# A change to a kernel

A Trainium2 kernel in raw Bass. Each change is traced through the code before it is run; then its result is given, and at the end why.

## The inputs

From the reference program:

~~~python
kernel_name = 'mk_xattn_seq_d1_seqx_r4_661fa9'
~~~

The reference program's inputs, by name, type and shape:

~~~text
x: float32 [32, 256, 256]
ctx_768: float32 [32, 256, 192]
L0_xattn_Wq1: float32 [256, 1024]
L0_xattn_Wk1: float32 [256, 1024]
L0_xattn_Wv1: float32 [256, 1024]
L0_xattn_Wo1: float32 [1024, 256]
L0_xattn_bo1: float32 [256]
L0_xattn_Wq2: float32 [256, 1024]
L0_xattn_Wk2: float32 [192, 1024]
L0_xattn_Wv2: float32 [192, 1024]
L0_xattn_Wo2: float32 [1024, 256]
L0_xattn_bo2: float32 [256]
L0_xattn_Wp: float32 [256, 2048]
L0_xattn_bp: float32 [2048]
L0_xattn_W2: float32 [1024, 256]
L0_xattn_b2: float32 [256]
L0_xattn_g1: float32 [256]
L0_xattn_be1: float32 [256]
L0_xattn_g2: float32 [256]
L0_xattn_be2: float32 [256]
L0_xattn_g3: float32 [256]
L0_xattn_be3: float32 [256]
~~~

## The kernel

This version passes the check below. Parts that the changes do not touch are left out, as marked.

~~~python
from contextlib import ExitStack
import concourse.bass as bass
from concourse import mybir
F32 = mybir.dt.float32
F32R = mybir.dt.float32r
ALU = mybir.AluOpType
ACT = mybir.ActivationFunctionType
AX_X = mybir.AxisListType.X
P = 128
DIM = 256
KT = DIM // P
SEQ = 256
TT = SEQ // P
HEADS = 16
DHEAD = 64
INNER = HEADS * DHEAD
PAIRS = HEADS // 2
CTX = 192
FF = 4 * DIM
EPS = 1e-5
SCALE = DHEAD ** -0.5
OWN = (slice(0, DHEAD), slice(DHEAD, P))
OTHER = OWN[::-1]
RING = 4
SCORES, TRANSPOSED, WEIGHTED, PROJECTED = 1, 3, 4, 5
V_PARTS = ((0, (0,)), (0, (1,)), (1, (0,)), (1, (1,)), (2, (0, 1)), (3, (0,)), (3, (1,)))
V_READY = (2, 4, 5, 7)
V_COLS = INNER // 4
FIRST, LOOP, LAST, DRAIN = range(4)
def counts(c):
    return not isinstance(c, int) or c > 0
def sequences(nc, eng, n, step):
    for p in range(PAIRS):
        step(0, p, FIRST)
    with nc.Fori(1, n - 1, engines=[eng.engine], hint_back_edge=True) as b:
        for p in range(PAIRS):
            step(b, p, LOOP)
    for p in range(PAIRS):
        step(n - 1, p, LAST)
    for p in range(PROJECTED):
        step(n, p, DRAIN)
def alive(part, p, lag):
    return p >= lag if part == FIRST else p < lag if part == DRAIN else True
def make_identity(nc, pool, ident, made):
    pool.memset(ident[:], 0.0).then_inc(made, 1)
    pool.wait_ge(made, 1)
    pool.affine_select(out=ident[:], in_=ident[:], compare_op=ALU.not_equal, fill=1.0, base=0,
                       pattern=[[-1, P]], channel_multiplier=1).then_inc(made, 1)
WEIGHTS = ("wq", "wk", "wv", "wo")
W_COLS = KT * INNER
class AttentionWeights:
    def __init__(self, buffer, loaded, sources, prefetched):
        self.buffer, self.loaded, self.prefetched = buffer, loaded, prefetched
        self.sources = dict(zip(WEIGHTS, sources))
    def raw(self, w):
        i = WEIGHTS.index(w)
        return self.buffer[:, i * W_COLS:(i + 1) * W_COLS]
    def count(self, w):
        return 48 if self.sources[w].shape[0] == CTX else 16
    def load(self, sp):
        for w, src in self.sources.items():
            dst = self.raw(w)
            if src.shape[0] == CTX:
                sp.dma_start(dst[:, 0:INNER], src[0:P, :]).then_inc(self.loaded[w], 16)
                sp.dma_start(dst[0:CTX - P, INNER:], src[P:CTX, :]).then_inc(self.loaded[w], 16)
                sp.dma_start(dst[CTX - P:P, INNER:], src[P:CTX, :]).then_inc(self.loaded[w], 16)
            else:
                sp.dma_start(dst.rearrange("p (k n) -> p k n", n=src.shape[1]),
                             src.rearrange("(k p) n -> p k n", p=P)).then_inc(self.loaded[w], 16)
class FeedForwardWeights:
    def __init__(self, buffer, loaded, wp, w2):
        self.loaded, self.wp, self.w2 = loaded, wp, w2
        self.raw_wp = buffer[:, 0:2 * W_COLS].rearrange("p (k n) -> p k n", k=KT)
        self.raw_w2 = buffer[:, 2 * W_COLS:3 * W_COLS].rearrange("p (k n) -> p k n", n=DIM)
    def load(self, sp):
        sp.dma_start(self.raw_wp, self.wp.rearrange("(k p) n -> p k n", p=P)).then_inc(self.loaded["wp"], 16)
        sp.dma_start(self.raw_w2, self.w2.rearrange("(k p) n -> p k n", p=P)).then_inc(self.loaded["w2"], 16)
def attention(nc, tag, x_in, ctx_in, x_out, weights, bo, gamma, beta, prefetch):
    n = x_in.shape[0]
    cross = ctx_in is not None
    with ExitStack() as es:
        def sb(name, shape, dt):
            return es.enter_context(nc.sbuf_tensor(tag + name, shape, dt))
        def bank(name, banks=1):
            return es.enter_context(nc.psum_tensor(tag + name, [P, banks * 512], F32))
        def sem(name):
            return es.enter_context(nc.semaphore(tag + name))
        w_hi = {w: sb("hi_" + w, [P, W_COLS], F32R) for w in WEIGHTS}
        w_lo = {w: sb("lo_" + w, [P, W_COLS], F32R) for w in WEIGHTS}
        by_k = {w: (w_hi[w][:].rearrange("p (k n) -> p k n", k=KT), w_lo[w][:].rearrange("p (k n) -> p k n", k=KT))
                for w in ("wq", "wk", "wv")}
        wo_hi = w_hi["wo"][:].rearrange("p (k n) -> p k n", k=PAIRS)
        wo_lo = w_lo["wo"][:].rearrange("p (k n) -> p k n", k=PAIRS)
        gamma_c = sb("gamma", [P, KT], F32)
        beta_c = sb("beta", [P, KT], F32)
# ... lines 96 to 106 left out
        rstd = sb("rstd", [P, TT], F32)
        h_t = sb("h_t", [P, KT, SEQ], F32)
        h_hi = sb("h_hi", [P, KT, SEQ], F32R)
        h_lo = sb("h_lo", [P, KT, SEQ], F32R)
        if cross:
            ct = sb("ct", [P, TT, DIM], F32)
            c_t = sb("c_t", [P, KT, SEQ], F32)
            c_hi = sb("c_hi", [P, KT, SEQ], F32R)
            c_lo = sb("c_lo", [P, SEQ], F32R)
        q_cat = sb("q_cat", [P, 2, 2, SEQ], F32R)
        k_cat = sb("k_cat", [P, 2, 2, SEQ], F32R)
# ... lines 118 to 141 left out
        ctx_loaded = sem("ctx_loaded")
        y_stored = sem("y_stored")
        xres_ready = sem("xres_ready")
        stats_ready = sem("stats_ready")
        meanvar_ready = sem("meanvar_ready")
        var_ready = sem("var_ready")
        rstd_ready = sem("rstd_ready")
        xnorm_ready = sem("xnorm_ready")
        h_transposed = sem("h_transposed")
        h_t_ready = sem("h_t_ready")
        h_hi_ready = sem("h_hi_ready")
        h_ready = sem("h_ready")
        c_transposed = sem("c_transposed")
        c_t_ready = sem("c_t_ready")
        c_hi_ready = sem("c_hi_ready")
        c_ready = sem("c_ready")
        qk_done = sem("qk_done")
        qk_hi_ready = sem("qk_hi_ready")
        qk_lo_ready = sem("qk_lo_ready")
        qk_ready = sem("qk_ready")
        v_done = sem("v_done")
        v_ready = sem("v_ready")
        scores_done = sem("scores_done")
        max_ready = sem("max_ready")
        neg_max_ready = sem("neg_max_ready")
        exps_done = sem("exps_done")
        inv_ready = sem("inv_ready")
        probs_ready = sem("probs_ready")
        probs_transposed = sem("probs_transposed")
        probs_t_ready = sem("probs_t_ready")
        pv_done = sem("pv_done")
        o_hi_ready = sem("o_hi_ready")
        o_ready = sem("o_ready")
        wo_done = sem("wo_done")
        y_added = sem("y_added")
        def rows(seq):
            return seq.rearrange("(t p) d -> p t d", p=P)
        block = es.enter_context(nc.Block())
        @block.sync
        def _(sp):
            def load_context(b):
                c = rows(ctx_in[b])
                sp.dma_start(ct[:, :, 0:CTX], c).then_inc(ctx_loaded, 16)
                sp.dma_start(ct[:, :, CTX:DIM], c[:, :, P:CTX]).then_inc(ctx_loaded, 16)
            sp.dma_start(xt[:], rows(x_in[0])).then_inc(x_loaded, 16)
            if cross:
                load_context(0)
            if not weights.prefetched:
                weights.load(sp)
            def load_next(b):
                sp.wait_ge(xnorm_ready, b)
                sp.dma_start(xt[:], rows(x_in[b])).then_inc(x_loaded, 16)
                if cross:
                    sp.wait_ge(c_transposed, b)
                    load_context(b)
            def load_residual(b):
                if counts(c := b):
                    sp.wait_ge(y_added, c)
                sp.dma_start(xres[:], rows(x_in[b])).then_inc(residual_loaded, 16)
            def store(b):
                sp.wait_ge(y_added, b + 1)
                sp.dma_start(rows(x_out[b]), yout[:]).then_inc(y_stored, 16)
            load_residual(0)
            load_next(1)
            prefetch(sp)
            with sp.Fori(1, n - 1) as b:
                load_next(b + 1)
                store(b - 1)
                load_residual(b)
            store(n - 2)
            load_residual(n - 1)
            store(n - 1)
            sp.wait_ge(y_stored, 16 * n)
        @block.gpsimd
        def _(pool):
            make_identity(nc, pool, ident, ident_made)
            pool.memset(minus_half[:], -0.5).then_inc(half_made, 1)
            pool.wait_ge(half_made, 1)
            def norm_power(b):
                pool.wait_ge(var_ready, b + 1)
                if counts(c := b):
                    pool.wait_ge(xnorm_ready, c)
                pool.tensor_tensor(rstd[:], var_eps[:], minus_half[:], ALU.pow).then_inc(rstd_ready, 1)
            def low_h(b):
                pool.wait_ge(h_hi_ready, b + 1)
                pool.tensor_tensor(h_lo[:], h_t[:], h_hi[:].bitcast(F32), ALU.subtract).then_inc(h_ready, 1)
            def residual(b):
                if counts(c := 16 * b):
                    pool.wait_ge(y_stored, c)
                pool.wait_ge(residual_loaded, 16 * (b + 1))
                bias = bo_row[:].unsqueeze(1).to_broadcast([P, TT, DIM])
                pool.tensor_tensor(xres[:], xres[:], bias, ALU.add).then_inc(xres_ready, 1)
            def step(b, p, part):
                g = PAIRS * b + p
                if part in (FIRST, LOOP) and p == 3:
                    norm_power(b + 1)
                if part in (FIRST, LOOP) and p == 7:
                    low_h(b + 1)
                if part != DRAIN and p == 6:
                    residual(b)
                if alive(part, p, SCORES):
                    s = g - SCORES
                    slot = (p - SCORES) % RING
                    for h in range(2):
                        pool.wait_ge(inv_ready, 2 * s + h + 1)
                        scale = row_inv[:, slot, TT * h:TT * h + TT].unsqueeze(2).to_broadcast([P, TT, SEQ])
                        pool.tensor_tensor(probs[:, slot, h], probs[:, slot, h], scale,
                                           ALU.mult).then_inc(probs_ready, 1)
            norm_power(0)
            low_h(0)
            pool.wait_ge(consts_loaded, 48)
            sequences(nc, pool, n, step)
        @block.scalar
        def _(act):
            with nc.allow_non_contiguous_dma(reason="columns of 128 scales"):
                act.dma_start(gamma_c[:], gamma.rearrange("(k p) -> p k", p=P)).then_inc(consts_loaded, 16)
                act.dma_start(beta_c[:], beta.rearrange("(k p) -> p k", p=P)).then_inc(consts_loaded, 16)
            act.dma_start(bo_row[:], bo.partition_broadcast(P)).then_inc(consts_loaded, 16)
            def weight_high(w):
                act.wait_ge(weights.loaded[w], weights.count(w))
                act.activation(w_hi[w][:], weights.raw(w), ACT.Copy).then_inc(w_hi_ready, 1)
            def exps(s, slot, h):
                act.wait_ge(neg_max_ready, 2 * s + h + 1)
                if counts(c := 2 * (s - RING + 1)):
                    act.wait_ge(probs_transposed, c)
                for t in range(TT):
                    i = TT * h + t
                    last = act.activation(probs[:, slot, h, t], scores[:, h, t], ACT.Exp, bias=neg_max[:, i:i + 1],
                                          scale=SCALE, accum_out=row_sum[:, slot, i:i + 1])
                last.then_inc(exps_done, 1)
            def scale_shift(b):
                act.wait_ge(h_transposed, b + 1)
                if counts(c := b):
                    act.wait_ge(h_ready, c)
                for k in range(KT):
                    last = act.activation(h_t[:, k], ps_misc[:, k * SEQ:(k + 1) * SEQ], ACT.Identity,
                                          bias=beta_c[:, k:k + 1], scale=gamma_c[:, k:k + 1])
                last.then_inc(h_t_ready, 1)
            def copy_v(b, p):
                quarter, tiles = V_PARTS[p]
                act.wait_ge(v_done, len(V_PARTS) * b + p + 1)
                if counts(c := PAIRS * (b - 1) + 2 * quarter + 2):
                    act.wait_ge(pv_done, c)
                act.activation(v[:, tiles[0]:tiles[-1] + 1, quarter * V_COLS:(quarter + 1) * V_COLS],
                               ps_misc[:, 0:len(tiles) * V_COLS].rearrange("p (t n) -> p t n", n=V_COLS),
                               ACT.Copy).then_inc(v_ready, 1)
            def step(b, p, part):
                g = PAIRS * b + p
                if part != DRAIN:
                    slot = p % 2
                    act.wait_ge(qk_done, g + 1)
                    if counts(c := 2 * (g - 1)):
                        act.wait_ge(scores_done, c)
                    act.activation(k_hi[:, slot], ps_qk[:, SEQ:2 * SEQ], ACT.Copy)
                    for h in range(2):
                        last = act.activation(q_cat[OWN[h], slot, h], ps_qk[OWN[h], 0:SEQ], ACT.Copy)
                    last.then_inc(qk_hi_ready, 1)
                if alive(part, p, SCORES):
                    for h in range(2):
                        exps(g - SCORES, (p - SCORES) % RING, h)
                if part != DRAIN and p < len(V_PARTS):
                    copy_v(b, p)
                if alive(part, p, TRANSPOSED):
                    s = g - TRANSPOSED
                    slot = (p - TRANSPOSED) % 2
                    for h in range(2):
                        act.wait_ge(probs_transposed, 2 * s + h + 1)
                        if counts(c := s - 1):
                            act.wait_ge(pv_done, c)
                        act.activation(probs_t[:, slot, h].rearrange("p t q -> p (t q)"), ps_pt[h][:],
                                       ACT.Copy).then_inc(probs_t_ready, 1)
                if alive(part, p, WEIGHTED):
                    slot = (p - WEIGHTED) % 2
                    act.wait_ge(pv_done, g - WEIGHTED + 1)
                    if counts(c := g - WEIGHTED - 1):
                        act.wait_ge(wo_done, c)
                    act.activation(o_hi[:, slot], ps_o[:, 0:SEQ], ACT.Copy).then_inc(o_hi_ready, 1)
                if part in (FIRST, LOOP) and p == 6:
                    scale_shift(b + 1)
            weight_high("wq")
            weight_high("wk")
            act.wait_ge(consts_loaded, 48)
            scale_shift(0)
            weight_high("wv")
            weight_high("wo")
            sequences(nc, act, n, step)
        @block.vector
        def _(dve):
            def norm_stats(b):
                dve.wait_ge(x_loaded, 16 * (b + 1))
                for t in range(TT):
                    nc.vector.bn_stats(stats[:, t], xt[:, t]).then_inc(stats_ready, 1)
                dve.wait_ge(stats_ready, TT * (b + 1))
                nc.vector.memset(pause[:], 0.0)
                for t in range(TT):
                    nc.vector.bn_aggr(meanvar[:, t], stats[:, t]).then_inc(meanvar_ready, 1)
                dve.wait_ge(meanvar_ready, TT * (b + 1))
                nc.vector.tensor_scalar(var_eps[:], meanvar[:, :, 1], EPS, None, ALU.add).then_inc(var_ready, 1)
            def norm_apply(b):
                dve.wait_ge(rstd_ready, b + 1)
                if counts(c := b):
                    dve.wait_ge(h_transposed, c)
                for t in range(TT):
                    last = nc.vector.tensor_scalar(xnorm[:, t], xt[:, t], meanvar[:, t, 0:1], rstd[:, t:t + 1],
                                                   ALU.subtract, ALU.mult)
                last.then_inc(xnorm_ready, 1)
            def context_copy(b):
                dve.wait_ge(c_transposed, b + 1)
                nc.vector.tensor_copy(c_t[:].rearrange("p k q -> p (k q)"), ps_misc[:]).then_inc(c_t_ready, 1)
            def high_h(b):
                dve.wait_ge(h_t_ready, b + 1)
                if counts(c := PAIRS * b):
                    dve.wait_ge(qk_done, c)
                if counts(c := len(V_PARTS) * b):
                    dve.wait_ge(v_done, c)
                nc.vector.tensor_copy(h_hi[:], h_t[:]).then_inc(h_hi_ready, 1)
            def high_context(b):
                dve.wait_ge(c_t_ready, b + 1)
                if counts(c := PAIRS * b):
                    dve.wait_ge(qk_done, c)
                if counts(c := len(V_PARTS) * b):
                    dve.wait_ge(v_done, c)
                nc.vector.tensor_copy(c_hi[:], c_t[:]).then_inc(c_hi_ready, 1)
            def low_context(b):
                dve.wait_ge(c_hi_ready, b + 1)
                nc.vector.tensor_tensor(c_lo[:], c_t[:, 0], c_hi[:, 0].bitcast(F32), ALU.subtract).then_inc(c_ready, 1)
                nc.vector.tensor_tensor(c_hi[64:P, 1], c_t[64:P, 1], c_hi[64:P, 1].bitcast(F32),
                                        ALU.subtract).then_inc(c_ready, 1)
            norm_stats(0)
            norm_apply(0)
            for i, w in enumerate(WEIGHTS):
                if w == "wv":
                    if cross:
                        context_copy(0)
                        high_context(0)
                        low_context(0)
                    high_h(0)
                dve.wait_ge(w_hi_ready, i + 1)
                nc.vector.tensor_tensor(w_lo[w][:], weights.raw(w), w_hi[w][:].bitcast(F32),
                                        ALU.subtract).then_inc(w_ready, 1)
            def extras(b, p, part):
                if p == PROJECTED - 1 and part != FIRST:
                    dve.wait_ge(wo_done, PAIRS * b)
                    dve.wait_ge(xres_ready, b)
                    nc.vector.tensor_tensor(yout[:].rearrange("p t d -> p (t d)"), ps_y[:],
                                            xres[:].rearrange("p t d -> p (t d)"), ALU.add).then_inc(y_added, 1)
                if part in (FIRST, LOOP):
                    if p == 2:
                        norm_stats(b + 1)
                    if p == 3:
                        norm_apply(b + 1)
                    if p == 5 and cross:
                        context_copy(b + 1)
            def low_parts(g, p):
                slot = p % 2
                dve.wait_ge(qk_hi_ready, g + 1)
                if counts(c := 2 * (g - 1)):
                    dve.wait_ge(scores_done, c)
                for h in range(2):
                    nc.vector.tensor_tensor(k_cat[OWN[h], slot, h], ps_qk[OWN[h], SEQ:2 * SEQ],
                                            k_hi[OWN[h], slot].bitcast(F32), ALU.subtract)
                    last = nc.vector.tensor_tensor(q_cat[OTHER[h], slot, h], ps_qk[OWN[h], 0:SEQ],
                                                   q_cat[OWN[h], slot, h].bitcast(F32), ALU.subtract)
                last.then_inc(qk_lo_ready, 1)
            def other_rows(p):
                slot = p % 2
                for h in range(2):
                    last = nc.vector.tensor_copy(k_cat[OTHER[h], slot, h], k_hi[OWN[h], slot].bitcast(F32))
                last.then_inc(qk_ready, 1)
            def inverse(s, slot, h):
                dve.wait_ge(exps_done, 2 * s + h + 1)
                nc.vector.reciprocal(row_inv[:, slot, TT * h:TT * h + TT],
                                     row_sum[:, slot, TT * h:TT * h + TT]).then_inc(inv_ready, 1)
            def step(b, p, part):
                g = PAIRS * b + p
                s = g - SCORES
                if alive(part, p, PROJECTED):
                    slot = (p - PROJECTED) % 2
                    dve.wait_ge(o_hi_ready, g - PROJECTED + 1)
                    if counts(c := g - PROJECTED - 1):
                        dve.wait_ge(wo_done, c)
                    nc.vector.tensor_tensor(o_lo[:, slot], ps_o[:, 0:SEQ], o_hi[:, slot].bitcast(F32),
                                            ALU.subtract).then_inc(o_ready, 1)
                if part in (FIRST, LOOP) and p == 7:
                    high_h(b + 1)
                    if cross:
                        high_context(b + 1)
                if alive(part, p, SCORES):
                    for h in range(2):
                        r = slice(TT * h, TT * h + TT)
                        dve.wait_ge(scores_done, 2 * s + h + 1)
                        nc.vector.tensor_reduce(row_max[:, r], scores[:, h], AX_X, ALU.max).then_inc(max_ready, 1)
                        dve.wait_ge(max_ready, 2 * s + h + 1)
                        nc.vector.tensor_scalar(neg_max[:, r], row_max[:, r], -SCALE, None,
                                                ALU.mult).then_inc(neg_max_ready, 1)
                if part in (FIRST, LOOP) and p == 7 and cross:
                    low_context(b + 1)
                if part != DRAIN:
                    low_parts(g, p)
                if alive(part, p, SCORES):
                    inverse(s, (p - SCORES) % RING, 0)
                if part != DRAIN:
                    other_rows(p)
                if alive(part, p, SCORES):
                    inverse(s, (p - SCORES) % RING, 1)
                extras(b, p, part)
            sequences(nc, dve, n, step)
        @block.tensor
        def _(pe):
            def terms(source_h, w):
                hi, lo = by_k[w]
                if source_h:
                    for k in range(KT):
                        yield h_hi[:, k], hi[:, k]
                        yield h_lo[:, k], hi[:, k]
                        yield h_hi[:, k], lo[:, k]
                else:
                    yield c_hi[:, 0], hi[:, 0]
                    yield c_lo[:], hi[:, 0]
                    yield c_hi[:, 0], lo[:, 0]
                    yield c_hi[:, 1], hi[:, 1]
                    yield c_hi[:, 1], lo[:, 1]
            def project_pair(out, p, source_h, w):
                passes = list(terms(source_h, w))
                for i, (a, m) in enumerate(passes):
                    last = nc.tensor.matmul(out, m[:, p * P:(p + 1) * P], a, start=i == 0, stop=i == len(passes) - 1)
                return last
            def project_v(b, p, part):
                quarter, tiles = V_PARTS[p]
                if counts(c := len(V_PARTS) * b + p):
                    pe.wait_ge(v_ready, c)
                if cross and part in (FIRST, LOOP) and p == 6:
                    pe.wait_ge(c_t_ready, b + 2)
                if part == FIRST and p == 0:
                    pe.wait_ge(w_ready, 3)
                passes = list(terms(not cross, "wv"))
                for i, t in enumerate(tiles):
                    for j, (a, m) in enumerate(passes):
                        last = nc.tensor.matmul(ps_misc[:, i * V_COLS:(i + 1) * V_COLS], a[:, t * P:(t + 1) * P],
                                                m[:, quarter * V_COLS:(quarter + 1) * V_COLS],
                                                start=j == 0, stop=j == len(passes) - 1)
                last.then_inc(v_done, 1)
            def transposes(src, done):
                for k in range(KT):
                    for t in range(TT):
                        last = nc.tensor.transpose(ps_misc[:, k * SEQ + t * P:k * SEQ + (t + 1) * P],
                                                   src[:, t, k * P:(k + 1) * P], ident[:])
                last.then_inc(done, 1)
            def transpose_h(b):
                pe.wait_ge(xnorm_ready, b + 1)
                if counts(c := len(V_PARTS) * b):
                    pe.wait_ge(v_ready, c)
                if cross:
                    pe.wait_ge(c_t_ready, b + 1)
                transposes(xnorm, h_transposed)
            def transpose_context(b):
                pe.wait_ge(ctx_loaded, 32 * (b + 1))
                if counts(c := len(V_PARTS) * b - 1):
                    pe.wait_ge(v_ready, c)
                transposes(ct, c_transposed)
            def step(b, p, part):
                g = PAIRS * b + p
                if part != DRAIN:
                    pe.wait_ge(h_ready, b + 1)
                    if cross:
                        pe.wait_ge(c_ready, 2 * (b + 1))
                    if counts(c := g):
                        pe.wait_ge(qk_lo_ready, c)
                    project_pair(ps_qk[:, 0:SEQ], p, True, "wq")
                    project_pair(ps_qk[:, SEQ:2 * SEQ], p, not cross, "wk").then_inc(qk_done, 1)
                if alive(part, p, SCORES):
                    s = g - SCORES
                    slot = (p - SCORES) % 2
                    pe.wait_ge(qk_ready, s + 1)
                    for h in range(2):
                        if counts(c := 2 * (s - 1) + h + 1):
                            pe.wait_ge(exps_done, c)
                        for t in range(TT):
                            nc.tensor.matmul(scores[:, h, t], q_cat[OWN[h], slot, h, t * P:(t + 1) * P],
                                             k_hi[OWN[h], slot], start=t == 0, stop=False, skip_group_check=True)
                        for t in range(TT):
                            last = nc.tensor.matmul(scores[:, h, t], q_cat[:, slot, h, t * P:(t + 1) * P],
                                                    k_cat[:, slot, h], start=False, stop=t == TT - 1,
                                                    skip_group_check=True)
                        last.then_inc(scores_done, 1)
                if part != DRAIN and p < len(V_PARTS):
                    project_v(b, p, part)
                if alive(part, p, TRANSPOSED):
                    s = g - TRANSPOSED
                    slot = (p - TRANSPOSED) % RING
                    for h in range(2):
                        pe.wait_ge(probs_ready, 2 * s + h + 1)
                        if counts(c := 2 * (s - 1) + h + 1):
                            pe.wait_ge(probs_t_ready, c)
                        for k in range(TT):
                            for t in range(TT):
                                last = nc.tensor.transpose(ps_pt[h][:, k * SEQ + t * P:k * SEQ + (t + 1) * P],
                                                           probs[:, slot, h, t, k * P:(k + 1) * P], ident[:])
                        last.then_inc(probs_transposed, 1)
                if alive(part, p, WEIGHTED):
                    s = g - WEIGHTED
                    q = (p - WEIGHTED) % PAIRS
                    seq = b if p >= WEIGHTED else b - 1
                    pe.wait_ge(v_ready, len(V_PARTS) * seq + V_READY[q // 2])
                    if counts(c := s):
                        pe.wait_ge(o_ready, c)
                    if counts(c := 2 * s + 2):
                        pe.wait_ge(probs_t_ready, c)
                    for k in range(TT):
                        for h in range(2):
                            c = (2 * q + h) * DHEAD
                            last = nc.tensor.matmul(
                                ps_o[DHEAD * h:DHEAD * (h + 1), 0:SEQ],
                                v[:, k, c:c + DHEAD], probs_t[:, q % 2, h, k], start=k == 0, stop=k == TT - 1)
                    last.then_inc(pv_done, 1)
                if alive(part, p, PROJECTED):
                    s = g - PROJECTED
                    q = (p - PROJECTED) % PAIRS
                    pe.wait_ge(o_ready, s + 1)
                    if part == FIRST and q == 0:
                        pe.wait_ge(w_ready, 4)
                    if q == 0:
                        if counts(c := b):
                            pe.wait_ge(y_added, c)
                    for t in range(TT):
                        for i, (a, m) in enumerate(((o_hi, wo_hi), (o_lo, wo_hi), (o_hi, wo_lo))):
                            last = nc.tensor.matmul(ps_y[:, t * DIM:(t + 1) * DIM], a[:, q % 2, t * P:(t + 1) * P],
                                                    m[:, q], start=q == 0 and t == 0 and i == 0,
                                                    stop=q == PAIRS - 1 and t == TT - 1 and i == 2,
                                                    skip_group_check=True)
                    last.then_inc(wo_done, 1)
                if part in (FIRST, LOOP):
                    if p == 5 and cross:
                        transpose_context(b + 1)
                    if p == 6:
                        transpose_h(b + 1)
            pe.wait_ge(ident_made, 2)
            if cross:
                transpose_context(0)
            transpose_h(0)
            pe.wait_ge(w_ready, 2)
            sequences(nc, pe, n, step)
GROUP = 2
GT = GROUP * TT
GTOK = GROUP * SEQ
HT = FF // P
WP_PARTS = (slice(FF, FF + 512), slice(0, 512), slice(FF + 512, 2 * FF), slice(512, FF))
DOWN = 2
def feed_forward(nc, tag, x_in, x_out, weights, bp, b2, gamma, beta):
    n = x_in.shape[0] // GROUP
    with ExitStack() as es:
        def sb(name, shape, dt):
            return es.enter_context(nc.sbuf_tensor(tag + name, shape, dt))
        def bank(name, banks=1):
            return es.enter_context(nc.psum_tensor(tag + name, [P, banks * 512], F32))
        def sem(name):
            return es.enter_context(nc.semaphore(tag + name))
# ... lines 599 to 616 left out
        rstd = sb("rstd", [P, GT], F32)
        h_t = sb("h_t", [P, KT, GTOK], F32)
        h_hi = sb("h_hi", [P, 2, KT, GTOK], F32R)
        h_lo = sb("h_lo", [P, 2, KT, GTOK], F32R)
        gelu = sb("gelu", [P, 2, GTOK], F32)
# ... lines 622 to 641 left out
        h_transposed = sem("h_transposed")
        h_t_ready = sem("h_t_ready")
        h_hi_ready = sem("h_hi_ready")
        h_ready = sem("h_ready")
        gate_done = sem("gate_done")
        a_done = sem("a_done")
# ... lines 648 to 655 left out
        def rows(group):
            return group.rearrange("(t p) d -> p t d", p=P)
        def groups(eng, step):
            for j in range(HT):
                step(0, 0, j, FIRST)
            with nc.Fori(1, n - 1, 2, engines=[eng.engine], hint_back_edge=True) as b:
                for j in range(HT):
                    step(b, 1, j, LOOP)
                for j in range(HT):
                    step(b + 1, 0, j, LOOP)
            for j in range(HT):
                step(n - 1, 1, j, LAST)
            for j in range(DOWN):
                step(n, 0, j, DRAIN)
# ... lines 670 to 672 left out
            def load(b, parity):
                if counts(c := b - 1):
                    sp.wait_ge(xnorm_ready, c)
                    sp.wait_ge(xres_ready, c)
                sp.dma_start(xt[:, parity], rows(x_in[b])).then_inc(x_loaded[parity], 16)
            def store(b):
                sp.wait_ge(y_added, 2 * (b + 1))
                sp.dma_start(rows(x_out[b]), yout[:]).then_inc(y_stored, 16)
# ... lines 681 to 698 left out
            def norm_power(b):
                pool.wait_ge(var_ready, b + 1)
                if counts(c := b):
                    pool.wait_ge(xnorm_ready, c)
                pool.tensor_tensor(rstd[:], var_eps[:], minus_half[:], ALU.pow).then_inc(rstd_ready, 1)
            def residual(b, parity):
                pool.wait_ge(x_loaded[parity], 8 * (b - parity) + 16)
                if counts(c := 2 * b):
                    pool.wait_ge(y_added, c)
                if counts(c := 16 * b):
                    pool.wait_ge(y_stored, c)
                bias = b2_row[:].unsqueeze(1).to_broadcast([P, GT, DIM])
                pool.tensor_tensor(xres[:], xt[:, parity], bias, ALU.add).then_inc(xres_ready, 1)
# ... lines 712 to 721 left out
        def _(act):
# ... lines 723 to 728 left out
            for cols in WP_PARTS:
                act.activation(wp_hi[:, :, cols], weights.raw_wp[:, :, cols], ACT.Copy).then_inc(w_hi_ready, 1)
            act.wait_ge(weights.loaded["w2"], 16)
            act.activation(w2_hi[:], weights.raw_w2, ACT.Copy).then_inc(w_hi_ready, 1)
            act.wait_ge(consts_loaded, 64)
            def step(b, parity, j, part):
# ... lines 735 to 744 left out
                if counts(c := i - 1):
                    act.wait_ge(down_done, c)
                act.activation(u_hi[:, slot], gated[:, slot], ACT.Copy).then_inc(u_hi_ready, 1)
            groups(act, step)
        @block.vector
        def _(dve):
            def norm_stats(b, parity):
                dve.wait_ge(x_loaded[parity], 8 * (b - parity) + 16)
                for t in range(GT):
                    nc.vector.bn_stats(stats[:, t], xt[:, parity, t]).then_inc(stats_ready, 1)
                dve.wait_ge(stats_ready, GT * (b + 1))
                nc.vector.memset(pause[:], 0.0)
                for t in range(GT):
                    nc.vector.bn_aggr(meanvar[:, t], stats[:, t]).then_inc(meanvar_ready, 1)
                dve.wait_ge(meanvar_ready, GT * (b + 1))
                nc.vector.tensor_scalar(var_eps[:], meanvar[:, :, 1], EPS, None, ALU.add).then_inc(var_ready, 1)
            def norm_apply(b, parity):
                dve.wait_ge(rstd_ready, b + 1)
                if counts(c := b):
                    dve.wait_ge(h_transposed, c)
                for t in range(GT):
                    last = nc.vector.tensor_scalar(xnorm[:, t], xt[:, parity, t], meanvar[:, t, 0:1], rstd[:, t:t + 1],
                                                   ALU.subtract, ALU.mult)
                last.then_inc(xnorm_ready, 1)
            def scale_shift(b):
                dve.wait_ge(h_transposed, b + 1)
                for k in range(KT):
                    last = nc.vector.tensor_scalar(h_t[:, k], ps_ht[:, k * GTOK:(k + 1) * GTOK], gamma_c[:, k:k + 1],
                                                   beta_c[:, k:k + 1], ALU.mult, ALU.add)
                last.then_inc(h_t_ready, 1)
            def split_h(b, parity):
                dve.wait_ge(h_t_ready, b + 1)
                if counts(c := HT * (b - 1)):
                    dve.wait_ge(a_done, c)
                nc.vector.tensor_copy(h_hi[:, parity], h_t[:]).then_inc(h_hi_ready, 1)
                dve.wait_ge(h_hi_ready, b + 1)
                nc.vector.tensor_tensor(h_lo[:, parity], h_t[:], h_hi[:, parity].bitcast(F32),
                                        ALU.subtract).then_inc(h_ready, 1)
            norm_stats(0, 0)
            norm_apply(0, 0)
# ... lines 785 to 787 left out
            for i, cols in enumerate(WP_PARTS):
                dve.wait_ge(w_hi_ready, i + 1)
                nc.vector.tensor_tensor(wp_lo[:, :, cols], weights.raw_wp[:, :, cols], wp_hi[:, :, cols].bitcast(F32),
                                        ALU.subtract).then_inc(w_ready, 1)
            dve.wait_ge(w_hi_ready, len(WP_PARTS) + 1)
            nc.vector.tensor_tensor(w2_lo[:], weights.raw_w2, w2_hi[:].bitcast(F32), ALU.subtract).then_inc(w_ready, 1)
            def step(b, parity, j, part):
                i = HT * b + j
                slot = j % 2
                if part != DRAIN:
# ... lines 798 to 801 left out
                    nc.vector.scalar_tensor_tensor(gated[:, slot], ps_a[slot][:], bp_c[:, j:j + 1], gelu[:, slot],
                                                   ALU.add, ALU.mult).then_inc(gated_ready, 1)
                if j == DOWN - 1 and part != FIRST:
                    dve.wait_ge(down_done, HT * b)
                    dve.wait_ge(xres_ready, b)
# ... lines 807 to 812 left out
                if part != DRAIN:
# ... lines 814 to 816 left out
                    nc.vector.tensor_tensor(u_lo[:, slot], gated[:, slot], u_hi[:, slot].bitcast(F32),
                                            ALU.subtract).then_inc(u_ready, 1)
                if part in (FIRST, LOOP):
                    if j == 2:
                        norm_stats(b + 1, 1 - parity)
# ... lines 822 to 829 left out
        def _(pe):
            def transpose_h(b):
                pe.wait_ge(xnorm_ready, b + 1)
                if counts(c := b):
                    pe.wait_ge(h_t_ready, c)
                for k in range(KT):
                    for t in range(GT):
                        last = nc.tensor.transpose(ps_ht[:, k * GTOK + t * P:k * GTOK + (t + 1) * P],
                                                   xnorm[:, t, k * P:(k + 1) * P], ident[:])
                last.then_inc(h_transposed, 1)
            def up(out, column, parity, done):
                passes = [t for k in range(KT) for t in ((wp_hi, h_hi, k), (wp_hi, h_lo, k), (wp_lo, h_hi, k))]
                for i, (w, h, k) in enumerate(passes):
                    last = nc.tensor.matmul(out, w[:, k, column:column + P], h[:, parity, k], start=i == 0, stop=i == 5)
                last.then_inc(done, 1)
            def step(b, parity, j, part):
                i = HT * b + j
                slot = j % 2
                if part != DRAIN:
                    pe.wait_ge(h_ready, b + 1)
                    if part == FIRST and j % 4 == 0:
                        pe.wait_ge(w_ready, 2 * (j // 4 + 1))
                    if counts(c := i - 1):
# ... lines 853 to 857 left out
                if alive(part, j, DOWN):
                    q = (j - DOWN) % HT
                    pe.wait_ge(u_ready, i - DOWN + 1)
                    if part == FIRST and q == 0:
                        pe.wait_ge(w_ready, len(WP_PARTS) + 1)
                    if q == 0:
                        if counts(c := 2 * b):
                            pe.wait_ge(y_added, c)
                    for t in range(GT):
                        for s, (a, m) in enumerate(((u_hi, w2_hi), (u_lo, w2_hi), (u_hi, w2_lo))):
                            last = nc.tensor.matmul(ps_y[:, t * DIM:(t + 1) * DIM], a[:, q % 2, t * P:(t + 1) * P],
                                                    m[:, q], start=q == 0 and t % 2 == 0 and s == 0,
                                                    stop=q == HT - 1 and t % 2 == 1 and s == 2,
                                                    skip_group_check=True)
                    last.then_inc(down_done, 1)
                if part in (FIRST, LOOP) and j == 4:
                    transpose_h(b + 1)
            pe.wait_ge(ident_made, 2)
            transpose_h(0)
            groups(pe, step)
_W = "L0_xattn_"
_INS = ["x", "ctx_768"] + [_W + w for w in (
    "Wq1", "Wk1", "Wv1", "Wo1", "bo1", "Wq2", "Wk2", "Wv2", "Wo2", "bo2", "Wp", "bp", "W2", "b2",
    "g1", "be1", "g2", "be2", "g3", "be3")]
def block_program(nc, a, out):
    x1 = nc.dram_tensor("after_self_attention", a["x"].shape, F32).ap()
    x2 = nc.dram_tensor("after_cross_attention", a["x"].shape, F32).ap()
    w = {k[len(_W):]: v for k, v in a.items() if k.startswith(_W)}
    with ExitStack() as es:
        raw = [es.enter_context(nc.sbuf_tensor(f"raw{i}", [P, len(WEIGHTS) * W_COLS], F32)) for i in range(2)]
        def loaded(tag, names):
            return {k: es.enter_context(nc.semaphore(f"{tag}loaded_{k}")) for k in names}
# ... lines 890 to 895 left out
def kernel(**inputs):
# ... lines 897 to 901 left out
    for name in _INS:
        arrays["in_" + name] = np.ascontiguousarray(inputs[name])
        aps[name] = nc.dram_tensor("in_" + name, arrays["in_" + name].shape, F32, kind="ExternalInput").ap()
    out = nc.dram_tensor("out", arrays["in_x"].shape, F32, kind="ExternalOutput").ap()
# ... lines 906 to 909 left out
~~~

## The check

Each version is built for the chip and then run in the instruction-level simulator with its race detector on. The run must end, and the outputs must be finite and agree with the reference within bounds. A version can fail by a data race, a semaphore race, a deadlock, NaN or inf, wrong values, a read of memory that it has not written, or a refusal by the build. The simulator fills memory that was never written with NaN and refuses most reads of bytes that still belong to an earlier tile.

## Change 1, to the kernel above

~~~diff
--- before.py
+++ after.py
@@ -225,6 +225,14 @@
             def low_h(b):
                 pool.wait_ge(h_hi_ready, b + 1)
                 pool.tensor_tensor(h_lo[:], h_t[:], h_hi[:].bitcast(F32), ALU.subtract).then_inc(h_ready, 1)
+            def low_context(b):
+                pool.wait_ge(c_hi_ready, b + 1)
+                pool.wait_ge(h_ready, b + 1)
+                pool.tensor_tensor(c_lo[:], c_t[:, 0], c_hi[:, 0].bitcast(F32), ALU.subtract).then_inc(c_ready, 1)
+                pool.wait_ge(c_ready, 2 * b + 1)
+                pool.tensor_tensor(c_hi[64:P, 1], c_t[64:P, 1], c_hi[64:P, 1].bitcast(F32),
+                                   ALU.subtract).then_inc(c_ready, 1)
+                pool.wait_ge(c_ready, 2 * (b + 1))
             def residual(b):
                 if counts(c := 16 * b):
                     pool.wait_ge(y_stored, c)
@@ -237,6 +245,8 @@
                     norm_power(b + 1)
                 if part in (FIRST, LOOP) and p == 7:
                     low_h(b + 1)
+                    if cross:
+                        low_context(b + 1)
                 if part != DRAIN and p == 6:
                     residual(b)
                 if alive(part, p, SCORES):
@@ -249,6 +259,8 @@
                                            ALU.mult).then_inc(probs_ready, 1)
             norm_power(0)
             low_h(0)
+            if cross:
+                low_context(0)
             pool.wait_ge(consts_loaded, 48)
             sequences(nc, pool, n, step)
         @block.scalar
@@ -277,6 +289,20 @@
                     last = act.activation(h_t[:, k], ps_misc[:, k * SEQ:(k + 1) * SEQ], ACT.Identity,
                                           bias=beta_c[:, k:k + 1], scale=gamma_c[:, k:k + 1])
                 last.then_inc(h_t_ready, 1)
+            def high_h(b):
+                act.wait_ge(h_t_ready, b + 1)
+                if counts(c := PAIRS * b):
+                    act.wait_ge(qk_done, c)
+                if counts(c := len(V_PARTS) * b):
+                    act.wait_ge(v_done, c)
+                act.activation(h_hi[:], h_t[:], ACT.Copy).then_inc(h_hi_ready, 1)
+            def high_context(b):
+                act.wait_ge(c_t_ready, b + 1)
+                if counts(c := PAIRS * b):
+                    act.wait_ge(qk_done, c)
+                if counts(c := len(V_PARTS) * b):
+                    act.wait_ge(v_done, c)
+                act.activation(c_hi[:], c_t[:], ACT.Copy).then_inc(c_hi_ready, 1)
             def copy_v(b, p):
                 quarter, tiles = V_PARTS[p]
                 act.wait_ge(v_done, len(V_PARTS) * b + p + 1)
@@ -296,6 +322,10 @@
                     for h in range(2):
                         last = act.activation(q_cat[OWN[h], slot, h], ps_qk[OWN[h], 0:SEQ], ACT.Copy)
                     last.then_inc(qk_hi_ready, 1)
+                if part in (FIRST, LOOP) and p == 7:
+                    high_h(b + 1)
+                    if cross:
+                        high_context(b + 1)
                 if alive(part, p, SCORES):
                     for h in range(2):
                         exps(g - SCORES, (p - SCORES) % RING, h)
@@ -322,6 +352,9 @@
             weight_high("wk")
             act.wait_ge(consts_loaded, 48)
             scale_shift(0)
+            high_h(0)
+            if cross:
+                high_context(0)
             weight_high("wv")
             weight_high("wo")
             sequences(nc, act, n, step)
@@ -348,34 +381,12 @@
             def context_copy(b):
                 dve.wait_ge(c_transposed, b + 1)
                 nc.vector.tensor_copy(c_t[:].rearrange("p k q -> p (k q)"), ps_misc[:]).then_inc(c_t_ready, 1)
-            def high_h(b):
-                dve.wait_ge(h_t_ready, b + 1)
-                if counts(c := PAIRS * b):
-                    dve.wait_ge(qk_done, c)
-                if counts(c := len(V_PARTS) * b):
-                    dve.wait_ge(v_done, c)
-                nc.vector.tensor_copy(h_hi[:], h_t[:]).then_inc(h_hi_ready, 1)
-            def high_context(b):
-                dve.wait_ge(c_t_ready, b + 1)
-                if counts(c := PAIRS * b):
-                    dve.wait_ge(qk_done, c)
-                if counts(c := len(V_PARTS) * b):
-                    dve.wait_ge(v_done, c)
-                nc.vector.tensor_copy(c_hi[:], c_t[:]).then_inc(c_hi_ready, 1)
-            def low_context(b):
-                dve.wait_ge(c_hi_ready, b + 1)
-                nc.vector.tensor_tensor(c_lo[:], c_t[:, 0], c_hi[:, 0].bitcast(F32), ALU.subtract).then_inc(c_ready, 1)
-                nc.vector.tensor_tensor(c_hi[64:P, 1], c_t[64:P, 1], c_hi[64:P, 1].bitcast(F32),
-                                        ALU.subtract).then_inc(c_ready, 1)
             norm_stats(0)
             norm_apply(0)
             for i, w in enumerate(WEIGHTS):
                 if w == "wv":
                     if cross:
                         context_copy(0)
-                        high_context(0)
-                        low_context(0)
-                    high_h(0)
                 dve.wait_ge(w_hi_ready, i + 1)
                 nc.vector.tensor_tensor(w_lo[w][:], weights.raw(w), w_hi[w][:].bitcast(F32),
                                         ALU.subtract).then_inc(w_ready, 1)
@@ -422,10 +433,6 @@
                         dve.wait_ge(wo_done, c)
                     nc.vector.tensor_tensor(o_lo[:, slot], ps_o[:, 0:SEQ], o_hi[:, slot].bitcast(F32),
                                             ALU.subtract).then_inc(o_ready, 1)
-                if part in (FIRST, LOOP) and p == 7:
-                    high_h(b + 1)
-                    if cross:
-                        high_context(b + 1)
                 if alive(part, p, SCORES):
                     for h in range(2):
                         r = slice(TT * h, TT * h + TT)
@@ -434,8 +441,6 @@
                         dve.wait_ge(max_ready, 2 * s + h + 1)
                         nc.vector.tensor_scalar(neg_max[:, r], row_max[:, r], -SCALE, None,
                                                 ALU.mult).then_inc(neg_max_ready, 1)
-                if part in (FIRST, LOOP) and p == 7 and cross:
-                    low_context(b + 1)
                 if part != DRAIN:
                     low_parts(g, p)
                 if alive(part, p, SCORES):
@@ -503,11 +508,11 @@
                 g = PAIRS * b + p
                 if part != DRAIN:
                     pe.wait_ge(h_ready, b + 1)
-                    if cross:
-                        pe.wait_ge(c_ready, 2 * (b + 1))
                     if counts(c := g):
                         pe.wait_ge(qk_lo_ready, c)
                     project_pair(ps_qk[:, 0:SEQ], p, True, "wq")
+                    if cross:
+                        pe.wait_ge(c_ready, 2 * (b + 1))
                     project_pair(ps_qk[:, SEQ:2 * SEQ], p, not cross, "wk").then_inc(qk_done, 1)
                 if alive(part, p, SCORES):
                     s = g - SCORES
~~~

### Trace

1. The hunks, in order.
 - Pool gains `low_context(b)`. It waits on `c_hi_ready` and `h_ready`, writes `c_lo`, rewrites `c_hi[64:P, 1]`, and increments `c_ready` twice with a wait after each.
 - Pool calls it after `low_h(b + 1)` at p == 7 when `cross`.
 - Pool calls `low_context(0)` in its set-up.
 - ACT gains `high_h` and `high_context`, which write `h_hi` and `c_hi`.
 - ACT calls them at p == 7, after the `qk_hi_ready` copies and before `exps`.
 - ACT calls them in set-up, between `scale_shift(0)` and `weight_high("wv")`.
 - DVE loses all three helpers, their set-up calls and their p == 7 calls.
 - PE waits on `c_ready` after the wq projection instead of before it.

2. Names and operands. `c_t`, `c_hi` and `c_lo` exist only when `cross`, and every added call to `high_context` or `low_context` is under `if cross`. ACT reads `h_t` [128, 2, 256] F32 in SBUF and writes `h_hi` F32R of the same shape. ACT may read and write SBUF. Pool's operands are `c_t`, `c_hi`, `c_lo`, all SBUF, so Pool's ban on PSUM is not touched. The second Pool instruction has all operands on partitions 64 to 127, which are cores 4 to 7 on their own partitions. Its output and `in1` are the same addresses element by element, so no element is read after another element's write. No buffer is added.

3. Does set-up deadlock now that ACT holds `high_context(0)` before `weight_high("wv")`?
 - DVE: `norm_apply(0)`, then w_hi_ready 1 and 2 (ACT's first two copies), then `context_copy(0)` on c_transposed 1. Only then comes w_hi_ready 3.
 - PE: `transpose_context(0)` needs ctx_loaded 32. `transpose_h(0)` needs xnorm_ready 1 and c_t_ready 1, both reached by DVE before its w_hi_ready 3 wait.
 - ACT: `scale_shift(0)` takes h_transposed 1, `high_h(0)` takes h_t_ready 1, `high_context(0)` takes c_t_ready 1, and then wv makes w_hi_ready 3.
 - Pool: h_hi_ready 1 gives h_ready 1, and c_hi_ready 1 gives c_ready 1 and 2.
 - PE then enters step 0 with w_ready 2. It needs w_ready 3 only in `project_v`, and DVE supplies it.
 The chain has no cycle. With `cross` false it is shorter and equally open.

4. ACT reads its own `h_t`. Is the read ordered behind the write in `scale_shift`? `last.then_inc(h_t_ready, 1)` sits on the k = 1 activation, and `high_h` waits `h_t_ready, b + 1`. ACT is strict FIFO by the Trainium skill's TensorE page, and the wait covers completion, so the read is fresh.

5. Middle trip, b = 1, p = 7, g = 15. ACT waits qk_done 16, copies, then `high_h(2)` waits h_t_ready 3 (own step 6), qk_done 16 and v_done 14. PE's fourteenth v increment comes in step 6, whose waits are v_ready 13 (ACT step 5) and c_t_ready 3 (DVE step 5). `high_context(2)` also needs c_t_ready 3. None depends on ACT's later `exps`. Pool at p == 7 needs h_hi_ready 3 and c_hi_ready 3, both issued before ACT's `exps`, so Pool then reaches its inv_ready waits. DVE step 7 needs scores_done and qk_hi_ready 16, which ACT incremented before `high_h`. PE at step 16 waits h_ready 3 and then c_ready 6, both from Pool. No cycle appears.

6. First and last trips. FIRST p = 7: `high_h(1)` waits qk_done 8 and v_done 7, and c_ready reaches 4. LOOP with b = n − 2 prepares n − 1. LAST and DRAIN are excluded by `part in (FIRST, LOOP)`, so no wait runs past the final count. c_ready ends at 2n, the value PE's last trip requires.

7. Can ACT overwrite `h_hi` while Pool's `low_h` or PE reads the previous one? Before `high_h(b + 1)`, `scale_shift(b + 1)` waited h_ready b + 1, closing Pool's read. PE's wq reads, and wk reads when not cross, end at qk_done 8(b + 1); v reads end at v_done 7(b + 1). `h_lo` is rewritten by `low_h(b + 1)` only after h_hi_ready b + 2, which follows those same ACT waits.

8. Can ACT overwrite `c_hi` while Pool's `low_context(b)` still works in it? The moved PE wait matters here. It still stands before the wk projection, and `then_inc(qk_done, 1)` is on wk's last matmul. Thus qk_done 8(b + 1) implies c_ready 2(b + 1), so both Pool instructions are complete. The v reads are covered by v_done. `c_lo` is rewritten by Pool after c_hi_ready b + 2, hence after PE's reads.

9. `context_copy(b + 1)` used to follow `high_context(b)` and `low_context(b)` on one queue. What orders it behind their reads of `c_t` now? `context_copy(b + 1)` waits c_transposed b + 2. PE increments that after step (b, 5), whose wk part already waited c_ready 2(b + 1). Pool raised it only after both of its `c_t` reads, and after c_hi_ready, which covers ACT's read. For b = 0: c_ready 2, then c_transposed 2, then the write. This write-after-read is closed transitively.

10. Does wq before the c_ready wait read or overwrite anything early? It reads `h_hi`, `h_lo` (h_ready, which includes h_hi_ready through Pool) and the wq weights (w_ready 2). It writes `ps_qk[:, 0:SEQ]` after `qk_lo_ready, c`, and DVE's low parts follow ACT's copies through qk_hi_ready. wk's start flag clears bits in the same bank after wq is finished, and wq gets no further accumulation. No other engine accesses that bank between them.

11. `ps_misc` hand-over. `context_copy` finishes before `transpose_h` by c_t_ready. `scale_shift(b + 1)` reads it, and the next v matmul comes after h_ready b + 2, which implies h_t_ready. The first edge did not come through the removed DVE waits; the second did, and ACT's `high_h` now has that wait on `h_t_ready`.

12. Semaphores. c_ready has Pool alone as incrementer, and its increments are separated by waits 2b + 1 and 2(b + 1), so each level names one instruction. h_hi_ready and c_hi_ready have ACT alone. Pool reads `c_t`, written by DVE, without waiting c_t_ready itself; c_hi_ready follows ACT's c_t_ready wait and supplies the order.

13. DVE neighbours after removal. At p = 7, `o_lo` is followed by the score reduction and then `low_parts`, as at other p. Their waits are scores_done, max_ready, qk_hi_ready and scores_done again, none from the removed helpers. `norm_stats` and `norm_apply` keep stats_ready, meanvar_ready, rstd_ready and h_transposed. No orphaned dependence is found.

14. Values. `c_hi[64:P, 1]` must hold the low part of channels 128 to 191 duplicated there. ACT copies the whole tile first, then Pool subtracts, as before. ACT Copy into F32R is how `k_hi` and the weights are split, and the subtraction uses the stored high value, so hi + lo still restores the operand.

15. Weighing. The riskiest new access is DVE's rewrite of `c_t` against reads on two other engines; `pe.wait_ge(c_ready, 2 * (b + 1))` ahead of wk and of c_transposed closes it. The set-up order closes too. Lines left out in `attention` hold declarations, a small remaining risk. The forecast is a pass.

Verdict before the run: it passes the check (chance of passing: 92 in 100).

### Result

The version passed the check.

## Why change 1 passed

A near version failed with a data race:

~~~text
RaceCondition: Serialization hazard (Pool instruction with Q7 core 0 reading SBUF partitions 64-79 then Pool instruction with Q7 core 4 reading SBUF partitions 64-79): the earlier instruction is Pool instruction #640 and engine Pool is only synchronized with Pool instructions through #639 when the current instruction issues; two Q7 cores both reading, or both writing, the same 16 SBUF partitions at the same time can corrupt data and hang the Pool engine (seen on trn2 hardware). Make the Pool engine wait for the earlier instruction's completion before it issues the current one.
Earlier instruction:
[cut]
~~~

From that version to this one:

~~~diff
--- before.py
+++ after.py
@@ -233,4 +233,5 @@
                 pool.tensor_tensor(c_hi[64:P, 1], c_t[64:P, 1], c_hi[64:P, 1].bitcast(F32),
                                    ALU.subtract).then_inc(c_ready, 1)
+                pool.wait_ge(c_ready, 2 * (b + 1))
             def residual(b):
                 if counts(c := 16 * b):
~~~

The easiest place to break was Pool's half-tile subtract on `c_hi[64:P, 1]`. By the settled rule, which the message bears out, a Pool compute instruction counts its Q7 cores from the operand's start partition. This one therefore has core 0 on partitions 64-79, while a start-0 instruction has core 4 there. Two cores reading the same 16 partitions at once is a hazard that is real on trn2.

Two waits isolate the instruction. `pool.wait_ge(c_ready, 2 * b + 1)` holds it behind the start-0 `c_lo` subtract. `pool.wait_ge(c_ready, 2 * (b + 1))` holds the next Pool instruction behind it.

The near version lacks only the second. Its message names core 0, then core 4, both reading 64-79, with Pool synchronized only through #639. Instruction #640 is likely the half-tile subtract. The later one is likely the `probs[:, slot, h]` multiply that follows at p == 7. Its `inv_ready` wait concerns the previous pair's exps, which do not depend on the new `c_ready` count. In set-up the first such multiply is already ordered through PE's `c_ready` wait, so the p == 7 call is the exposed one.

The trace in hindsight. The forecast was right, but the trace missed the main risk. Step 2 is false: "which are cores 4 to 7 on their own partitions". With start 64 the cores are 0 to 3, core 0 taking 64-79, and the near version's message shows it.

Step 12 cites both `c_ready` waits but credits them only with making semaphore levels unambiguous. Step 15 ranks the `c_t` rewrite as riskiest. The arguments of steps 8 and 9, that `c_ready` before wk carries the order into `qk_done` and `c_transposed`, recount correctly. Step 10 rests partly on the undisclosed declaration of `ps_qk`. The pass supports the closures of `c_hi`, `c_t` and the set-up order in the simulator; no chip run is shown.

To carry over. When work moves to Pool on an operand that starts above partition 0, count the Q7 cores from that start, and look for a completion wait both before and after it against neighbouring Pool instructions with another start.
